# Tail tiles of the routed adapter kernel: output evacuation shared between ScalarE and VectorE, with matching waits on the storing and multiplying engines

A Trainium2 kernel in raw Bass, reviewed for correctness before it was run.

## The reference

~~~python
import numpy as np
import jax
import jax.numpy as jnp
def _softmax(x, axis=-1):
    return jax.nn.softmax(x, axis=axis)
def _gelu(x):
    return jax.nn.gelu(x, approximate=True)
def _silu(x):
    return jax.nn.silu(x)
def _sigmoid(x):
    return jax.nn.sigmoid(x)
def _layernorm(x, axis=-1, eps=1e-05):
    m = jnp.mean(x, axis=axis, keepdims=True)
    v = jnp.var(x, axis=axis, keepdims=True)
    return (x - m) / jnp.sqrt(v + eps)
def _scatter_add(tgt, idx, src, axis=0):
    return tgt.at[idx].add(src)
def _segment_sum(src, seg, n):
    return jax.ops.segment_sum(src, seg, n)
kernel_name = 'mk_cond_resid_d1_seqx_r8_a8d91d'
def setup_inputs(seed: int=0):
    np.random.seed(seed)
    _w = jnp.asarray
    def _rec_inputs():
        import jax
        import jax.numpy as jnp
        _rk = jax.random.key(seed)
        x = -0.000125 + 0.9999 * jax.random.normal(jax.random.fold_in(_rk, 1), (128, 32, 512), jnp.float32)
        _lenS = 32 - jax.random.randint(jax.random.fold_in(_rk, 7), (128,), 0, max(1, 32 // 4) + 1, jnp.int32)
        _lenS2 = 32 - jax.random.randint(jax.random.fold_in(_rk, 8), (128,), 0, max(1, 32 // 4) + 1, jnp.int32)
        itok_B_3_7 = jax.random.randint(jax.random.fold_in(_rk, 11), (128,), 3, 8, jnp.int32)
        return (x, itok_B_3_7)
    x, itok_B_3_7 = _rec_inputs()
    def _L0_cond_setup():
        import jax, jax.numpy as jnp
        import numpy as np
        MAX_LORAS, OUT, IN = (8, 512, 512)
        B, S = (4, 256)
        key = jax.random.key(seed)
        k1, k2, k3 = jax.random.split(key, 3)
        x = jax.random.normal(k1, (B, S, IN), dtype=jnp.float32)
        weight = jax.random.normal(k2, (MAX_LORAS, OUT, IN), dtype=jnp.float32) * 0.02
        adapter_ids = jax.random.randint(k3, (B,), 0, MAX_LORAS, dtype=jnp.int32)
        return {'x': x, 'weight': weight, 'adapter_ids': adapter_ids}
    _L0_cond_all = _L0_cond_setup()
    _L0_cond_in = {k: v for k, v in _L0_cond_all.items() if k in ('weight',)}
    del _L0_cond_all
    return {'x': x, 'itok_B_3_7': itok_B_3_7, 'L0_cond_weight': _L0_cond_in['weight']}
def reference(x, itok_B_3_7, L0_cond_weight):
    import jax
    import jax.numpy as jnp
    def _L0_cond_ref(x, weight, adapter_ids):
        import jax, jax.numpy as jnp
        import numpy as np
        MAX_LORAS, OUT, IN = (8, 512, 512)
        B, S = (4, 256)
        w = weight[adapter_ids]
        return jnp.einsum('bsi,boi->bso', x, w)
    x = x + _L0_cond_ref(x, L0_cond_weight, itok_B_3_7)
    return x
_drawn_inputs = setup_inputs
def setup_inputs(seed=0):
    import zlib
    import numpy as np
    out = dict(_drawn_inputs(seed))
    spreads = {}
    factors = {}
    for name, (base, spread) in spreads.items():
        noise = np.random.default_rng([zlib.crc32(name.encode()), seed]).standard_normal(out[name].shape)
        drawn = base * np.exp(spread * noise) if base else spread * noise
        out[name] = jnp.asarray(drawn.astype(out[name].dtype))
    for name, factor in factors.items():
        out[name] = (out[name] * factor).astype(out[name].dtype)
    return out
~~~

## The kernel before

This version passed the check below.

~~~python
from contextlib import ExitStack
import numpy as np
import concourse.bass as bass
from concourse import mybir
from concourse.alu_op_type import AluOpType as ALU
B, S, D, ADAPTERS = 128, 32, 512, 8
P = 128
SEQS = P // S
MIN_TILES = B // SEQS
FIRST_TILES = 2
MAX_TILES = FIRST_TILES + (B + (ADAPTERS - 1) * (SEQS - 1)) // SEQS
SLOTS = SEQS * MAX_TILES
CHUNKS = D // P
W_PITCH = D + 64
X_BUFS = 10
XT_BUFS = 4
W_BUFS = 2
NEEDED_FROM = (0, 2, 7, 11, 15, 20, 24, 28)
OUT_BANKS = 4
OUT_BUFS = 8
LEAD = XT_BUFS
TAIL_FROM = 31
PAIR = 2
NEXT_SLOTS = 6 * SEQS
FIRST_ADAPTER = ADAPTERS - 1
FIRST_KEY = 2048
POOL_TILE = 3
WARM = 2 * P
WARM_UPS = (8, 1, 7, 3, 6)
FIRST_ORDER = (("hi", "hi", 0), ("hi", "lo", 0), ("hi", "hi", 1), ("hi", "lo", 1), ("hi", "hi", 2), ("lo", "hi", 0),
               ("lo", "hi", 1), ("lo", "hi", 2), ("hi", "lo", 2), ("hi", "hi", 3), ("lo", "hi", 3), ("hi", "lo", 3))
NO_ROW = B * S
TAIL_SLOTS = SLOTS - SEQS * TAIL_FROM
KEY = ADAPTERS
MAX_KEY = B * KEY + ADAPTERS - 1 + FIRST_KEY
IN_TABLE = "the table is written from slots that the program has counted itself, all below this bound"
def routed_adapter_kernel(nc, x_t, ids, w_t, out):
    f32, f32r, bf16, i32 = (mybir.dt.float32, mybir.dt.float32r, mybir.dt.bfloat16, mybir.dt.int32)
    COPY = mybir.ActivationFunctionType.Copy
    SP_ENGINE, ACT_ENGINE, POOL_ENGINE = mybir.EngineType.SP, mybir.EngineType.Activation, mybir.EngineType.Pool
    out_rows = out.rearrange("b s d -> (b s) d")
    ctx = ExitStack()
    with ctx:
        def sb(name, shape, dt):
            return ctx.enter_context(nc.sbuf_tensor(name, shape, dt))
        def ps(name, shape, dt):
            return ctx.enter_context(nc.psum_tensor(name, shape, dt))
        def sem(name):
            return ctx.enter_context(nc.semaphore(name))
        w_hi = sb("w_hi", [P, ADAPTERS, CHUNKS, D], f32r)
        w_lo = sb("w_lo", [P, ADAPTERS, CHUNKS, D], f32r)
        w_raw = [sb(f"w_raw{n}", [P, CHUNKS, D], f32) for n in range(W_BUFS)]
        x_raw = [sb(f"x_raw{n}", [P, SEQS, CHUNKS, S], f32) for n in range(X_BUFS)]
        xt_hi = [sb(f"xt_hi{n}", [P, CHUNKS, SEQS, S], f32r) for n in range(XT_BUFS)]
        xt_lo = [sb(f"xt_lo{n}", [P, CHUNKS, SEQS, S], f32r) for n in range(XT_BUFS)]
        out_tile = [sb(f"out_tile{n}", [P, D], f32) for n in range(OUT_BUFS)]
        row_of = sb("row_of", [P, MAX_TILES], i32)
        at_of = sb("at_of", [1, SLOTS], i32)
        spare = sb("spare", [1, TAIL_SLOTS], f32)
        seq_to = sb("seq_to", [1, TAIL_SLOTS], i32)
        rank_of_tile = sb("rank_of_tile", [1, MAX_TILES], i32)
        tile_count = sb("tile_count", [1, 1], i32)
        tail_count = sb("tail_count", [1, 1], i32)
        identity = sb("identity", [P, CHUNKS, P], f32)
        earlier = sb("earlier", [P, P], bf16)
        ones = nc.const_aps.tensor(1.0, [P, WARM], bf16)
        own_weight = sb("own_weight", [P, 2 * ADAPTERS], f32)
        adapter_no = sb("adapter_no", [P, 2 * ADAPTERS], f32)
        ids_row = sb("ids_row", [1, B], i32)
        from_end = sb("from_end", [1, B], f32)
        first_from_end = sb("first_from_end", [1, B], f32)
        first_at = sb("first_at", [1, FIRST_TILES * SEQS], i32)
        sum_base = sb("sum_base", [1, 2 * ADAPTERS], bf16)
        least_tiles = sb("least_tiles", [P, ADAPTERS], f32)
        place_no = sb("place_no", [P, SLOTS], f32)
        to_end = sb("to_end", [P, P], bf16)
        row_in_seq = sb("row_in_seq", [P, 1], i32)
        row_base = sb("row_base", [P, 1], f32)
        ids_bf = sb("ids_bf", [1, B], bf16)
        own = sb("own", [P, 2 * ADAPTERS], bf16)
        tiles_i = sb("tiles_i", [P, ADAPTERS], i32)
        sorted_key = sb("sorted_key", [1, ADAPTERS], i32)
        masked = sb("masked", [P, ADAPTERS], f32)
        own_key = sb("own_key", [P, 1], f32)
        own_rank = sb("own_rank", [P, 1], f32)
        own_rank_b = sb("own_rank_b", [P, 1], bf16)
        first_tile = sb("first_tile", [P, 1], f32)
        place = sb("place", [P, 1], f32)
        in_slot = sb("in_slot", [P, SLOTS], bf16)
        tiles_f = sb("tiles_f", [1, 1], f32)
        warm = sb("warm", [1, 1], f32)
        out_ps = [ps(f"out_ps{n}", [P, D], f32) for n in range(OUT_BANKS)]
        earlier_ps = ps("earlier_ps", [P, ADAPTERS + 1], f32)
        slot_ps = ps("slot_ps", [P, SLOTS], f32)
        rank_ps = ps("rank_ps", [1, MAX_TILES], f32)
        warm_ps = ps("warm_ps", [P, WARM], f32)
        count_ps = out_ps[OUT_BANKS - 1]
        sums, keys, counts = (count_ps[:, 0:2 * ADAPTERS], count_ps[:, 0:ADAPTERS], count_ps[:, ADAPTERS:2 * ADAPTERS])
        is_own = own[:, ADAPTERS:2 * ADAPTERS]
        ids_ps = earlier_ps[:, ADAPTERS:ADAPTERS + 1]
        ids_row_loaded = sem("ids_row_loaded")
        ids_cast = sem("ids_cast")
        ids_turned = sem("ids_turned")
        constants_ready = sem("constants_ready")
        identity_clean = sem("identity_clean")
        own_ready = sem("own_ready")
        first_found = sem("first_found")
        earlier_counted = sem("earlier_counted")
        counts_ready = sem("counts_ready")
        ranks_ready = sem("ranks_ready")
        slots_ready = sem("slots_ready")
        slots_summed = sem("slots_summed")
        seqs_ready = sem("seqs_ready")
        rows_ready = sem("rows_ready")
        tables_ready = sem("tables_ready")
        route_step = sem("route_step")
        x_loaded = [sem(f"x_loaded{n}") for n in range(X_BUFS)]
        pool_x_loaded = sem("pool_x_loaded")
        w0_loaded = [sem(f"w0_loaded{c}") for c in range(CHUNKS)]
        w1_loaded = [sem(f"w1_loaded{c}") for c in range(CHUNKS)]
        w_loaded = [sem(f"w_loaded{n}") for n in range(W_BUFS)]
        x0_half_ready = sem("x0_half_ready")
        x_hi_ready = sem("x_hi_ready")
        x_lo_ready = sem("x_lo_ready")
        w0_plus_one = sem("w0_plus_one")
        w_plus_one = sem("w_plus_one")
        w_hi_ready = sem("w_hi_ready")
        w_lo_ready = sem("w_lo_ready")
        product_ready = sem("product_ready")
        out_copied = sem("out_copied")
        stored = [sem(f"stored{n}") for n in range(OUT_BUFS)]
        tail_stored = sem("tail_stored")
        all_stored = sem("all_stored")
        CONSTANTS = {"from_end": 1, "adapter_no": 2, "own_weight": 4, "earlier": 7, "sum_base": 8, "to_end": 9, "place_no": 10,
                     "least_tiles": 12, "row_in_seq": 13, "identity": 14}
        def load_rank_0(eng, chunks):
            for c in chunks:
                eng.dma_start(w_raw[0][:, c, :], w_t[FIRST_ADAPTER, c, :, 0:D]).then_inc(w0_loaded[c], 16)
        def wait_w_loaded(eng, rank, c):
            if rank == 0:
                eng.wait_ge(w0_loaded[c], 16)
            elif rank == 1:
                eng.wait_ge(w1_loaded[c], 16)
            else:
                eng.wait_ge(w_loaded[rank % W_BUFS], 16 * (rank // W_BUFS))
        def weight_steps(t):
            if t == NEEDED_FROM[1] - 1:
                return [(1, c) for c in range(CHUNKS)]
            return [(j, c) for j in range(2, ADAPTERS) for c in range(CHUNKS) if t == NEEDED_FROM[j] - 2 + c // 2]
        def weight_loads(t):
            return [j for j in range(2, ADAPTERS) if t == NEEDED_FROM[j] - 5]
        def add_one(eng, j, chunks):
            diagonal = w_raw[j % W_BUFS][:, :, :].rearrange("p c (k o) -> p (c k) o", o=P)[
                :, chunks.start * (CHUNKS + 1):(chunks.stop - 1) * (CHUNKS + 1) + 1:CHUNKS + 1, :]
            return eng.tensor_tensor(diagonal, diagonal, identity[:, chunks, :], ALU.add)
        def values_of(engine, table, columns, highest):
            _, values = nc.values_load_multi_w_load_instructions(
                table[0:1, columns], engines=[engine], min_val=0, max_val=highest,
                skip_runtime_bounds_check_because=IN_TABLE)
            return values
        def load_x(eng, n, m, b, loaded=None):
            eng.dma_start(x_raw[n][:, m, :, :], x_t[bass.ds(b, 1), :, :, :].rearrange("b p c r -> (b p) c r")
                          ).then_inc(x_loaded[n] if loaded is None else loaded, 16)
        def store(eng, n, m, b):
            eng.dma_start(out[bass.ds(b, 1), :, :].rearrange("b s d -> (b s) d"),
                          out_tile[n][S * m:S * m + S, :]).then_inc(tail_stored, 16)
        def conditional(eng, t, tiles):
            return eng.If(tiles > t)
        block = ctx.enter_context(nc.Block())
        @block.sync
        def _(sp):
            sp.dma_start(ids_row[:, :], ids.rearrange("(o b) -> o b", o=1)).then_inc(ids_row_loaded, 16)
            load_rank_0(sp, (1, 3))
            def load_tile(t, values):
                n = t % X_BUFS
                if t >= X_BUFS:
                    sp.wait_ge(x_lo_ready, t - X_BUFS + 1)
                for m, b in enumerate(values):
                    load_x(sp, n, m, b)
            def load_pair(t):
                values = values_of(SP_ENGINE, at_of, slice(SEQS * t, SEQS * (t + PAIR)), B)
                for i in range(PAIR):
                    load_tile(t + i, values[SEQS * i:SEQS * i + SEQS])
            sp.wait_ge(first_found, 1)
            first = values_of(SP_ENGINE, first_at, slice(0, FIRST_TILES * SEQS), B)
            load_tile(0, first[0:2])
            load_tile(1, first[SEQS:2 * SEQS])
            sp.wait_ge(seqs_ready, 1)
            load_tile(2, values_of(SP_ENGINE, at_of, slice(2 * SEQS, 3 * SEQS), B))
            load_pair(4)
            sp.wait_ge(seqs_ready, 2)
            for t in range(NEXT_SLOTS // SEQS, MIN_TILES, PAIR):
                load_pair(t)
            sp.wait_ge(tables_ready, 2)
            tiles = sp.value_load(tile_count[0:1, 0:1], min_val=MIN_TILES, max_val=MAX_TILES)
            for t in range(MIN_TILES, MAX_TILES):
                with conditional(sp, t, tiles):
                    load_tile(t, values_of(SP_ENGINE, at_of, slice(SEQS * t, SEQS * t + SEQS), B))
            tail = values_of(SP_ENGINE, seq_to, slice(0, TAIL_SLOTS // 2), B + TAIL_SLOTS - 1)
            def store_tile(t):
                sp.wait_ge(out_copied, t + 1)
                for m in range(2):
                    store(sp, t % OUT_BUFS, m, tail[2 * (t - TAIL_FROM) + m])
            for t in range(TAIL_FROM, MIN_TILES):
                store_tile(t)
            for t in range(MIN_TILES, MAX_TILES):
                with conditional(sp, t, tiles):
                    store_tile(t)
            tail_tiles = sp.value_load(tail_count[0:1, 0:1], min_val=MIN_TILES - TAIL_FROM, max_val=MAX_TILES - TAIL_FROM)
            sp.wait_ge(tail_stored, tail_tiles * (16 * SEQS))
            sp.sem_inc(all_stored, 1)
        @block.gpsimd
        def _(pool):
            def iota(out_, pattern, base, per_partition):
                nc.gpsimd.iota(out_, pattern, base=base, channel_multiplier=per_partition,
                               allow_small_or_imprecise_dtypes=True).then_inc(constants_ready, 1)
            iota(from_end[:, :], [[-1, B]], B, 0)
            iota(adapter_no[:, :], [[0, 2], [1, ADAPTERS]], 0, 0)
            nc.gpsimd.memset(own_weight[:, 0:ADAPTERS], float(KEY)).then_inc(constants_ready, 1)
            nc.gpsimd.memset(own_weight[:, ADAPTERS:2 * ADAPTERS], 1.0).then_inc(constants_ready, 1)
            iota(sum_base[:, 0:ADAPTERS], [[1, ADAPTERS]], 0, 0)
            nc.gpsimd.memset(sum_base[:, ADAPTERS:2 * ADAPTERS], 1.5).then_inc(constants_ready, 1)
            nc.gpsimd.affine_select(out=earlier[:, :], in_=ones[:, 0:P], compare_op=ALU.is_ge, fill=0.0,
                                    base=-1, pattern=[[1, P]], channel_multiplier=-1).then_inc(constants_ready, 1)
            pool.wait_ge(constants_ready, CONSTANTS["earlier"])
            nc.gpsimd.memset(sum_base[:, FIRST_ADAPTER:FIRST_ADAPTER + 1], float(FIRST_KEY)).then_inc(constants_ready, 1)
            iota(to_end[:, :], [[0, P]], B, -1)
            iota(place_no[:, :], [[1, SLOTS]], 0, 0)
            nc.gpsimd.memset(least_tiles[:, :], 0.0).then_inc(constants_ready, 1)
            pool.wait_ge(constants_ready, CONSTANTS["least_tiles"] - 1)
            nc.gpsimd.memset(least_tiles[:, FIRST_ADAPTER:FIRST_ADAPTER + 1], float(FIRST_TILES)).then_inc(constants_ready, 1)
            nc.gpsimd.iota(row_in_seq[:, :], [[0, 1]], base=0, channel_multiplier=1).then_inc(constants_ready, 1)
            nc.gpsimd.memset(identity[:, :, :], 0.0).then_inc(identity_clean, 1)
            pool.wait_ge(identity_clean, 1)
            nc.gpsimd.affine_select(out=identity[:, :, :], in_=identity[:, :, :], compare_op=ALU.not_equal, fill=1.0,
                                    base=0, pattern=[[0, CHUNKS], [-1, P]], channel_multiplier=1).then_inc(constants_ready, 1)
            pool.wait_ge(constants_ready, CONSTANTS["identity"])
            for c in range(CHUNKS):
                wait_w_loaded(pool, 0, c)
                add_one(nc.gpsimd, 0, slice(c, c + 1)).then_inc(w0_plus_one, 1)
            pool.wait_ge(seqs_ready, 1)
            for m, b in enumerate(values_of(POOL_ENGINE, at_of, slice(POOL_TILE * SEQS, (POOL_TILE + 1) * SEQS), B)):
                load_x(pool, POOL_TILE, m, b, pool_x_loaded)
            pool.wait_ge(rows_ready, 1)
            for t in range(TAIL_FROM):
                n = t % OUT_BUFS
                pool.wait_ge(out_copied, t + 1)
                nc.gpsimd.indirect_dma_start(
                    out=out_rows, out_offset=bass.IndirectOffsetOnAxis(ap=row_of[:, t:t + 1], axis=0),
                    in_=out_tile[n][:, :], in_offset=None,
                    bounds_check=NO_ROW - 1, oob_is_err=False).then_inc(stored[n], 16)
            for n in range(OUT_BUFS):
                pool.wait_ge(stored[n], 16 * ((TAIL_FROM - 1 - n) // OUT_BUFS + 1))
        @block.scalar
        def _(act):
            nc.scalar.activation(warm[:, :], ones[0:1, 0:1], COPY)
            load_rank_0(act, (0, 2))
            act.wait_ge(first_found, 1)
            for m, b in enumerate(values_of(ACT_ENGINE, first_at, slice(2, SEQS), B)):
                load_x(act, 0, m + 2, b)
            def load_rank_1(a, c):
                act.dma_start(w_raw[1][:, c, :], w_t[bass.ds(a, 1), c, :, 0:D].rearrange("a p o -> (a p) o")
                              ).then_inc(w1_loaded[c], 16)
            def load_rank(j):
                n = j % W_BUFS
                k = act.value_load(sorted_key[0:1, j:j + 1], min_val=0, max_val=MAX_KEY)
                act.wait_ge(w_lo_ready, (j - W_BUFS) * CHUNKS + CHUNKS)
                act.dma_start(w_raw[n][:, :, :], w_t[bass.ds(k & (KEY - 1), 1), :, :, 0:D].rearrange("a c p o -> p (a c) o"),
                              cond=k >= KEY, max_dma_last_dim=4 * D).then_inc(w_loaded[n], 16)
            def x_hi_part(t, chunks):
                return nc.scalar.activation(xt_hi[t % XT_BUFS][:, chunks, :, :],
                                            x_raw[t % X_BUFS][:, :, chunks, :].rearrange("p m c r -> p c m r"), COPY)
            def split_x(t):
                if t == POOL_TILE:
                    act.wait_ge(pool_x_loaded, 16 * SEQS)
                else:
                    by_pool = t % X_BUFS == POOL_TILE
                    act.wait_ge(x_loaded[t % X_BUFS], 16 * SEQS * (t // X_BUFS + (not by_pool)))
                if t >= XT_BUFS:
                    act.wait_ge(product_ready, t - XT_BUFS + 1)
                if t == 0:
                    x_hi_part(t, slice(0, CHUNKS // 2)).then_inc(x0_half_ready, 1)
                    x_hi_part(t, slice(CHUNKS // 2, CHUNKS)).then_inc(x_hi_ready, 1)
                else:
                    x_hi_part(t, slice(0, CHUNKS)).then_inc(x_hi_ready, 1)
            def split_weight(j, c):
                if j == 0:
                    act.wait_ge(w0_plus_one, c + 1)
                else:
                    act.wait_ge(w_plus_one, c + 1 if j == 1 else CHUNKS + j - 1)
                nc.scalar.activation(w_hi[:, j, c, :], w_raw[j % W_BUFS][:, c, :], COPY).then_inc(w_hi_ready, 1)
            def copy_out(t):
                n = t % OUT_BUFS
                act.wait_ge(product_ready, t + 1)
                if t >= OUT_BUFS:
                    act.wait_ge(stored[n], 16 * (t // OUT_BUFS))
                nc.scalar.activation(out_tile[n][:, :], out_ps[t % OUT_BANKS][:, :], COPY).then_inc(out_copied, 1)
            def copy_out_and_store(t):
                copy_out(t)
                act.wait_ge(out_copied, t + 1)
                for m in range(2):
                    store(act, t % OUT_BUFS, m + 2, tail[2 * (t - TAIL_FROM) + m])
            split_weight(0, 0)
            split_weight(0, 1)
            split_x(0)
            split_weight(0, 2)
            split_weight(0, 3)
            split_x(1)
            act.wait_ge(ranks_ready, 1)
            second = act.value_load(sorted_key[0:1, 1:2], min_val=0, max_val=MAX_KEY) & (KEY - 1)
            load_rank_1(second, 0)
            split_x(2)
            load_rank_1(second, 1)
            load_rank_1(second, 2)
            split_x(3)
            load_rank_1(second, 3)
            for t in range(MIN_TILES - LEAD):
                copy_out(t)
                split_x(t + LEAD)
                for j, c in weight_steps(t):
                    split_weight(j, c)
                for j in weight_loads(t):
                    load_rank(j)
            act.wait_ge(tables_ready, 2)
            tiles = act.value_load(tile_count[0:1, 0:1], min_val=MIN_TILES, max_val=MAX_TILES)
            tail = values_of(ACT_ENGINE, seq_to, slice(TAIL_SLOTS // 2, TAIL_SLOTS), B + TAIL_SLOTS - 1)
            for t in range(MIN_TILES - LEAD, MAX_TILES):
                if t < TAIL_FROM:
                    copy_out(t)
                elif t < MIN_TILES:
                    copy_out_and_store(t)
                else:
                    with conditional(act, t, tiles):
                        copy_out_and_store(t)
                if t + LEAD < MAX_TILES:
                    with conditional(act, t + LEAD, tiles):
                        split_x(t + LEAD)
        @block.vector
        def _(dve):
            steps = [0]
            def link(ins):
                steps[0] += 1
                ins.then_inc(route_step, 1)
                dve.wait_ge(route_step, steps[0])
            first, rest = slice(FIRST_TILES * SEQS, NEXT_SLOTS), slice(NEXT_SLOTS, SLOTS)
            dve.wait_ge(constants_ready, CONSTANTS["from_end"])
            dve.wait_ge(ids_row_loaded, 16)
            nc.vector.scalar_tensor_tensor(out=first_from_end[:, :], in0=ids_row[:, :], scalar=float(FIRST_ADAPTER),
                                           in1=from_end[:, :], op0=ALU.is_equal, op1=ALU.mult).then_inc(route_step, 1)
            nc.vector.tensor_copy(ids_bf[:, :], ids_row[:, :]).then_inc(ids_cast, 1)
            steps[0] += 1
            dve.wait_ge(route_step, steps[0])
            nc.vector.max(first_at[:, :], first_from_end[:, :]).then_inc(first_found, 1)
            dve.wait_ge(constants_ready, CONSTANTS["own_weight"])
            dve.wait_ge(ids_turned, 1)
            nc.vector.scalar_tensor_tensor(out=own[:, :], in0=adapter_no[:, :], scalar=ids_ps, in1=own_weight[:, :],
                                           op0=ALU.is_equal, op1=ALU.mult).then_inc(own_ready, 1)
            dve.wait_ge(counts_ready, 1)
            nc.vector.tensor_tensor_reduce(out=masked[:, :], in0=keys, in1=is_own, scale=1.0,
                                           scalar=0.0, op0=ALU.mult, op1=ALU.add, accum_out=own_key[:, 0:1]
                                           ).then_inc(route_step, 1)
            dve.wait_ge(constants_ready, CONSTANTS["least_tiles"])
            nc.vector.scalar_tensor_tensor(out=tiles_i[:, :], in0=counts, scalar=1.0 / SEQS, in1=least_tiles[:, :],
                                           op0=ALU.mult, op1=ALU.max).then_inc(route_step, 1)
            steps[0] += 2
            dve.wait_ge(route_step, steps[0])
            nc.vector.scalar_tensor_tensor(out=masked[:, :], in0=keys, scalar=own_key[:, 0:1], in1=tiles_i[:, :],
                                           op0=ALU.is_gt, op1=ALU.mult, accum_out=first_tile[:, 0:1]
                                           ).then_inc(route_step, 1)
            steps[0] += 1
            dve.wait_ge(route_step, steps[0])
            dve.wait_ge(earlier_counted, 1)
            link(nc.vector.tensor_tensor_reduce(out=masked[:, :], in0=earlier_ps[:, 0:ADAPTERS], in1=is_own,
                                                scale=1.0 / SEQS, scalar=first_tile[:, 0:1], op0=ALU.mult, op1=ALU.add,
                                                accum_out=place[:, 0:1]))
            nc.vector.tensor_scalar(in_slot[:, :], place_no[:, :], 1.0 / SEQS, place[:, 0:1], ALU.mult, ALU.is_equal
                                    ).then_inc(slots_ready, 1)
            link(nc.vector.tensor_scalar(masked[:, :], keys, own_key[:, 0:1], None, ALU.is_gt))
            link(nc.vector.tensor_reduce(out=own_rank[:, :], in_=masked[:, :], axis=mybir.AxisListType.X, op=ALU.add))
            nc.vector.tensor_copy(own_rank_b[:, :], own_rank[:, :]).then_inc(slots_ready, 1)
            dve.wait_ge(slots_summed, 1)
            nc.vector.tensor_copy(at_of[0:1, first], slot_ps[0:1, first]).then_inc(seqs_ready, 1)
            def split_weight(j, c):
                dve.wait_ge(w_hi_ready, j * CHUNKS + c + 1)
                nc.vector.tensor_tensor(w_lo[:, j, c, :], w_raw[j % W_BUFS][:, c, :], w_hi[:, j, c, :].bitcast(f32),
                                        ALU.subtract).then_inc(w_lo_ready, 1)
            def split_x(t):
                dve.wait_ge(x_hi_ready, t + 1)
                nc.vector.tensor_tensor(xt_lo[t % XT_BUFS][:, :, :, :],
                                        x_raw[t % X_BUFS][:, :, :, :].rearrange("p m c r -> p c m r"),
                                        xt_hi[t % XT_BUFS][:, :, :, :].bitcast(f32), ALU.subtract).then_inc(x_lo_ready, 1)
            split_weight(0, 0)
            split_weight(0, 1)
            split_x(0)
            split_weight(0, 2)
            split_weight(0, 3)
            nc.vector.max(sorted_key[0:1, :], keys[0:1, :]).then_inc(ranks_ready, 1)
            nc.vector.tensor_copy(at_of[0:1, rest], slot_ps[0:1, rest]).then_inc(seqs_ready, 1)
            dve.wait_ge(slots_summed, 2)
            nc.vector.tensor_copy(rank_of_tile[0:1, :], rank_ps[:, :]).then_inc(tables_ready, 1)
            split_x(1)
            link(nc.vector.tensor_scalar(row_in_seq[:, :], row_in_seq[:, :], S - 1, None, ALU.bitwise_and))
            link(nc.vector.tensor_scalar(row_base[:, :], row_in_seq[:, :], float(NO_ROW), None, ALU.add))
            by_place = slot_ps[:, :].rearrange("p (t m) -> p m t", m=SEQS)
            for m in range(SEQS):
                rows = slice(S * m, S * m + S)
                last = nc.vector.tensor_scalar(row_of[rows, :], by_place[rows, m, :], -float(S),
                                               row_base[rows, 0:1], ALU.mult, ALU.add)
            last.then_inc(rows_ready, 1)
            split_x(2)
            tail = slice(SLOTS - TAIL_SLOTS, SLOTS)
            link(nc.vector.scalar_tensor_tensor(out=spare[0:1, :], in0=slot_ps[0:1, tail], scalar=0.0,
                                                in1=place_no[0:1, 0:TAIL_SLOTS], op0=ALU.is_equal, op1=ALU.mult))
            link(nc.vector.tensor_scalar(spare[0:1, :], spare[0:1, :], float(B), None, ALU.add))
            by_half = seq_to[0:1, :].rearrange("o (h t m) -> o t h m", h=2, m=SEQS // 2)
            link(nc.vector.tensor_tensor(by_half, spare[0:1, :].rearrange("o (t h m) -> o t h m", h=2, m=SEQS // 2),
                                         slot_ps[0:1, tail].rearrange("o (t h m) -> o t h m", h=2, m=SEQS // 2), ALU.subtract))
            link(nc.vector.tensor_reduce(out=tiles_f[0:1, :], in_=tiles_i[0:1, :], axis=mybir.AxisListType.X, op=ALU.add))
            link(nc.vector.tensor_scalar(tail_count[0:1, :], tiles_f[0:1, :], -float(TAIL_FROM), None, ALU.add))
            nc.vector.tensor_copy(tile_count[0:1, :], tiles_f[0:1, :]).then_inc(tables_ready, 1)
            split_x(3)
            for t in range(MIN_TILES - LEAD):
                split_x(t + LEAD)
                for j, c in weight_steps(t):
                    if j == 1 and c == 0:
                        for k in range(CHUNKS):
                            wait_w_loaded(dve, j, k)
                            add_one(nc.vector, j, slice(k, k + 1)).then_inc(w_plus_one, 1)
                    elif c == 0:
                        wait_w_loaded(dve, j, c)
                        add_one(nc.vector, j, slice(0, CHUNKS)).then_inc(w_plus_one, 1)
                    split_weight(j, c)
            dve.wait_ge(tables_ready, 2)
            tiles = dve.value_load(tile_count[0:1, 0:1], min_val=MIN_TILES, max_val=MAX_TILES)
            for t in range(MIN_TILES, MAX_TILES):
                with conditional(dve, t, tiles):
                    split_x(t)
        @block.tensor
        def _(pe):
            def keep_warm(count):
                for _ in range(count):
                    nc.tensor.matmul(warm_ps[:, :], ones[:, 0:P], ones[:, :], start=True, stop=True)
            keep_warm(WARM_UPS[0])
            pe.wait_ge(ids_cast, 1)
            nc.tensor.matmul(ids_ps, ids_bf[:, :], ones[0:1, 0:1], start=True, stop=True).then_inc(ids_turned, 1)
            pe.wait_ge(constants_ready, CONSTANTS["to_end"])
            nc.tensor.matmul(sums, ones[0:1, 0:P], sum_base[:, :], start=True, stop=False)
            keep_warm(WARM_UPS[1])
            pe.wait_ge(own_ready, 1)
            nc.tensor.matmul(sums, ones[:, 0:P], own[:, :], start=False, stop=True).then_inc(counts_ready, 1)
            nc.tensor.matmul(earlier_ps[:, 0:ADAPTERS], earlier[:, :], is_own, start=True, stop=True).then_inc(earlier_counted, 1)
            keep_warm(WARM_UPS[2])
            pe.wait_ge(slots_ready, 1)
            nc.tensor.matmul(slot_ps[:, :], to_end[:, :], in_slot[:, :], start=True, stop=True).then_inc(slots_summed, 1)
            keep_warm(WARM_UPS[3])
            pe.wait_ge(slots_ready, 2)
            nc.tensor.matmul(rank_ps[:, :], own_rank_b[:, :], in_slot[:, :].rearrange("b (t m) -> b m t", m=SEQS)[:, 0, :],
                             start=True, stop=True).then_inc(slots_summed, 1)
            keep_warm(WARM_UPS[4])
            def multiply(t, rank):
                n, k = t % OUT_BANKS, t % XT_BUFS
                lefts, rights = {"hi": xt_hi, "lo": xt_lo}, {"hi": w_hi, "lo": w_lo}
                def product(left, right, c, start, stop):
                    return nc.tensor.matmul(out_ps[n][:, :], lefts[left][k][:, c, :, :].rearrange("p m r -> p (m r)"),
                                            rights[right][:, bass.ds(rank, 1), c, :].rearrange("p a o -> p (a o)"),
                                            start=start, stop=stop)
                if t == 0:
                    for i, (left, right, c) in enumerate(FIRST_ORDER):
                        if right == "lo":
                            pe.wait_ge(w_lo_ready, c + 1)
                        elif left == "hi":
                            pe.wait_ge(w_hi_ready, c + 1)
                            if c == 0:
                                pe.wait_ge(x0_half_ready, 1)
                            elif c == CHUNKS // 2:
                                pe.wait_ge(x_hi_ready, 1)
                        elif c == 0:
                            pe.wait_ge(x_lo_ready, 1)
                        last = product(left, right, c, i == 0, i == len(FIRST_ORDER) - 1)
                    last.then_inc(product_ready, 1)
                    return
                if t >= OUT_BANKS:
                    pe.wait_ge(out_copied, t - OUT_BANKS + 1)
                elif t == OUT_BANKS - 1:
                    pe.wait_ge(ranks_ready, 1)
                pe.wait_ge(w_lo_ready, rank * CHUNKS + CHUNKS)
                pe.wait_ge(x_hi_ready, t + 1)
                for c in range(CHUNKS):
                    product("hi", "hi", c, c == 0, False)
                    product("hi", "lo", c, False, False)
                pe.wait_ge(x_lo_ready, t + 1)
                for c in range(CHUNKS):
                    last = product("lo", "hi", c, False, c == CHUNKS - 1)
                last.then_inc(product_ready, 1)
            def rank_of(t):
                return pe.value_load(rank_of_tile[0:1, t:t + 1], min_val=0, max_val=ADAPTERS - 1)
            multiply(0, 0)
            for t in range(1, FIRST_TILES):
                multiply(t, 0)
            pe.wait_ge(tables_ready, 1)
            for t in range(FIRST_TILES, MIN_TILES):
                multiply(t, rank_of(t))
            pe.wait_ge(tables_ready, 2)
            tiles = pe.value_load(tile_count[0:1, 0:1], min_val=MIN_TILES, max_val=MAX_TILES)
            for t in range(MIN_TILES, MAX_TILES):
                with conditional(pe, t, tiles):
                    multiply(t, rank_of(t))
def kernel(**inputs):
    import concourse.bacc as bacc
    from concourse.bass_utils import run_bass_kernel_spmd
    x = np.asarray(inputs["x"])
    weight = np.asarray(inputs["L0_cond_weight"])
    x_t = np.zeros((B + 1, P, CHUNKS, S), x.dtype)
    x_t[1:] = x.reshape(B, S, CHUNKS, P).transpose(0, 3, 2, 1)[::-1]
    w_t = np.zeros((ADAPTERS, CHUNKS, P, W_PITCH), weight.dtype)
    w_t[:, :, :, :D] = weight.reshape(ADAPTERS, D, CHUNKS, P).transpose(0, 2, 3, 1)
    arrays = {"in_x": x_t, "in_ids": np.ascontiguousarray(inputs["itok_B_3_7"]), "in_weight": w_t}
    nc = bacc.Bacc("TRN2", target_bir_lowering=False, num_devices=1)
    args = [nc.dram_tensor(name, a.shape, mybir.dt.from_np(a.dtype), kind="ExternalInput").ap()
            for name, a in arrays.items()]
    out = nc.dram_tensor("out", (B + TAIL_SLOTS, S, D), mybir.dt.float32, kind="ExternalOutput").ap()
    routed_adapter_kernel(nc, *args, out)
    result = run_bass_kernel_spmd(nc, [arrays], core_ids=[0])
    return np.asarray(result.results[0]["out"])[:B]
~~~

## The change

The last tiles (from `TAIL_FROM` on) leave PSUM in two column halves: ScalarE copies columns 0 to 255 and VectorE copies columns 256 to 511, so each final copy takes about half as long. A new semaphore, `tail_half_copied`, tells both storing engines and TensorE that VectorE's half is out. VectorE runs its half `HALF_LAG` tiles behind its own `split_x` so that the operand pipeline stays fed. SP also computes the final landing count before the tail stores, which takes that work off the kernel's end.

~~~diff
--- before.py
+++ after.py
@@ -20,8 +20,9 @@
 OUT_BUFS = 8
 LEAD = XT_BUFS
 TAIL_FROM = 31
 PAIR = 2
+HALF_LAG = 2
 NEXT_SLOTS = 6 * SEQS
 FIRST_ADAPTER = ADAPTERS - 1
 FIRST_KEY = 2048
 POOL_TILE = 3
@@ -127,8 +128,9 @@
         w_hi_ready = sem("w_hi_ready")
         w_lo_ready = sem("w_lo_ready")
         product_ready = sem("product_ready")
         out_copied = sem("out_copied")
+        tail_half_copied = sem("tail_half_copied")
         stored = [sem(f"stored{n}") for n in range(OUT_BUFS)]
         tail_stored = sem("tail_stored")
         all_stored = sem("all_stored")
         CONSTANTS = {"from_end": 1, "adapter_no": 2, "own_weight": 4, "earlier": 7, "sum_base": 8, "to_end": 9, "place_no": 10,
@@ -196,19 +198,21 @@
             for t in range(MIN_TILES, MAX_TILES):
                 with conditional(sp, t, tiles):
                     load_tile(t, values_of(SP_ENGINE, at_of, slice(SEQS * t, SEQS * t + SEQS), B))
             tail = values_of(SP_ENGINE, seq_to, slice(0, TAIL_SLOTS // 2), B + TAIL_SLOTS - 1)
+            tail_tiles = sp.value_load(tail_count[0:1, 0:1], min_val=MIN_TILES - TAIL_FROM, max_val=MAX_TILES - TAIL_FROM)
+            tail_landings = sp.snap(tail_tiles * (16 * SEQS))
             def store_tile(t):
                 sp.wait_ge(out_copied, t + 1)
+                sp.wait_ge(tail_half_copied, t - TAIL_FROM + 1)
                 for m in range(2):
                     store(sp, t % OUT_BUFS, m, tail[2 * (t - TAIL_FROM) + m])
             for t in range(TAIL_FROM, MIN_TILES):
                 store_tile(t)
             for t in range(MIN_TILES, MAX_TILES):
                 with conditional(sp, t, tiles):
                     store_tile(t)
-            tail_tiles = sp.value_load(tail_count[0:1, 0:1], min_val=MIN_TILES - TAIL_FROM, max_val=MAX_TILES - TAIL_FROM)
-            sp.wait_ge(tail_stored, tail_tiles * (16 * SEQS))
+            sp.wait_ge(tail_stored, tail_landings)
             sp.sem_inc(all_stored, 1)
         @block.gpsimd
         def _(pool):
             def iota(out_, pattern, base, per_partition):
@@ -293,12 +297,14 @@
                 n = t % OUT_BUFS
                 act.wait_ge(product_ready, t + 1)
                 if t >= OUT_BUFS:
                     act.wait_ge(stored[n], 16 * (t // OUT_BUFS))
-                nc.scalar.activation(out_tile[n][:, :], out_ps[t % OUT_BANKS][:, :], COPY).then_inc(out_copied, 1)
+                mine = slice(0, D if t < TAIL_FROM else D // 2)
+                nc.scalar.activation(out_tile[n][:, mine], out_ps[t % OUT_BANKS][:, mine], COPY).then_inc(out_copied, 1)
             def copy_out_and_store(t):
                 copy_out(t)
                 act.wait_ge(out_copied, t + 1)
+                act.wait_ge(tail_half_copied, t - TAIL_FROM + 1)
                 for m in range(2):
                     store(act, t % OUT_BUFS, m + 2, tail[2 * (t - TAIL_FROM) + m])
             split_weight(0, 0)
             split_weight(0, 1)
@@ -431,11 +437,23 @@
                         add_one(nc.vector, j, slice(0, CHUNKS)).then_inc(w_plus_one, 1)
                     split_weight(j, c)
             dve.wait_ge(tables_ready, 2)
             tiles = dve.value_load(tile_count[0:1, 0:1], min_val=MIN_TILES, max_val=MAX_TILES)
-            for t in range(MIN_TILES, MAX_TILES):
-                with conditional(dve, t, tiles):
-                    split_x(t)
+            def copy_half(t):
+                n = t % OUT_BUFS
+                dve.wait_ge(product_ready, t + 1)
+                dve.wait_ge(stored[n], 16 * (t // OUT_BUFS))
+                nc.vector.tensor_copy(out_tile[n][:, D // 2:D], out_ps[t % OUT_BANKS][:, D // 2:D]).then_inc(tail_half_copied, 1)
+            for t in range(TAIL_FROM, MAX_TILES + HALF_LAG):
+                if MIN_TILES <= t < MAX_TILES:
+                    with conditional(dve, t, tiles):
+                        split_x(t)
+                late = t - HALF_LAG
+                if TAIL_FROM <= late < MIN_TILES:
+                    copy_half(late)
+                elif MIN_TILES <= late:
+                    with conditional(dve, late, tiles):
+                        copy_half(late)
         @block.tensor
         def _(pe):
             def keep_warm(count):
                 for _ in range(count):
@@ -480,8 +498,10 @@
                     last.then_inc(product_ready, 1)
                     return
                 if t >= OUT_BANKS:
                     pe.wait_ge(out_copied, t - OUT_BANKS + 1)
+                    if t - OUT_BANKS >= TAIL_FROM:
+                        pe.wait_ge(tail_half_copied, t - OUT_BANKS - TAIL_FROM + 1)
                 elif t == OUT_BANKS - 1:
                     pe.wait_ge(ranks_ready, 1)
                 pe.wait_ge(w_lo_ready, rank * CHUNKS + CHUNKS)
                 pe.wait_ge(x_hi_ready, t + 1)
~~~

## The check

The check is the build for the chip, then a run in the instruction-level simulator with its race detector on. The run must end, and the outputs must be finite and agree with the reference within bounds. The ways it can end:

A. it passes
B. a data race: two accesses to the same memory (SBUF, PSUM or DRAM) that nothing orders, a PSUM bank conflict among them
C. a semaphore race: a wait that different increments can meet, or an increment or clear that is not ordered with a wait and can change what the wait sees
D. deadlock or hang: instructions wait on each other for ever, whether the build finds the cycle, the simulator stops, or the run times out
E. NaN or inf turns up in an output or on the way
F. wrong values: finite, but they differ from the reference by more than the check allows
G. a read of memory that was never written or still holds another tile's data, or an access out of bounds
H. the build refuses the kernel: no space, an operand or instruction that the hardware rules do not allow, or a check of the builder such as low-precision accumulation
I. the chip stops the program with an error

## The review, before the run

Constants: `MIN_TILES` = 32, `MAX_TILES` = 39, `TAIL_FROM` = 31, `OUT_BANKS` = 4, `OUT_BUFS` = 8. The tail is tiles 31 to 38.

**PSUM bank of a tail tile (least trust).** `out_ps[n]` is `[P, D]` f32, which is 2 KiB per partition, exactly one bank.
- ScalarE runs `nc.scalar.activation(out_tile[n][:, mine], out_ps[t % OUT_BANKS][:, mine], COPY)` after `act.wait_ge(product_ready, t + 1)`.
- VectorE runs `nc.vector.tensor_copy(out_tile[n][:, D // 2:D], out_ps[t % OUT_BANKS][:, D // 2:D])` after `dve.wait_ge(product_ready, t + 1)`.
- Both read the same bank on all four quadrants, and one increment releases both. ScalarE waits on `tail_half_copied` only after its own copy. VectorE never waits on `out_copied`. Neither read is ordered before the other.
- For tile 31, VectorE has only `split_x(32)` and `split_x(33)` ahead of `copy_half(31)`. Both can finish before product 31, so the two reads can start together. That simultaneous start is the purpose of the change.
- Disjoint columns do not help. The Trainium skill's page "PSUM — Partial Sum Buffer" counts ScalarE and VectorE on one bank and quadrant as a collision, reads against reads and disjoint columns included.
- The earlier version gave each output bank a single evacuating engine. Its other PSUM readers do not overlap another engine in a bank: TensorE waits on `ranks_ready` before reusing `count_ps`.
- The open question is whether the detector applies the bank rule to two reads or only to pairs with a write.

**TensorE overwriting a bank.** `multiply(35)` is the first to reuse a half-copied bank. It waits for `out_copied` 32 and `tail_half_copied` 35-4-31+1 = 1, so both halves of tile 31 are out. For t from 4 to 34 the previous reader was ScalarE alone. Safe.

**Output buffers.** Tiles 31 to 38 use buffers 7, 0, ..., 6 once each. `copy_half(31)` waits for `stored[7]` ≥ 48, and tiles 7, 15 and 23 give 48. `copy_half(32)` waits for `stored[0]` ≥ 64, from tiles 0, 8, 16 and 24. Tile 38 needs `stored[6]` ≥ 64, from 6, 14, 22 and 30. Each wait is for the full total. Safe.

**Stores.** SP and ScalarE both wait on `out_copied` t+1 and `tail_half_copied` t-30 before a store reads the tile. The two halves cover all 512 columns. Safe.

**Increment counts.** The VectorE loop runs t = 31 to 40, so `late` reaches 38. `copy_half(31)` is unconditional, and 32 to 38 use the same `tiles > late` condition as the other engines. Only VectorE increments `tail_half_copied`, in order.

**Deadlock.** VectorE's order is split 32, split 33, half 31, split 34, half 32, split 35, half 33, and so on.
- ScalarE issues splits 32 to 34 before copy 31, then waits for half 31 before split 35. Half 31 needs split 33, product 31 and the stores of tiles 7, 15 and 23, so it is reachable.
- Split 35 unblocks half 33, for which ScalarE waits only at tile 33.
- Product 35 needs half 31, which precedes split 35 on VectorE.
- With a lag of 2 against a lead of 4 no cycle closes, up to 39 tiles and down to 32.

**SP scalars.** `tail_count` is loaded after the existing `sp.wait_ge(tables_ready, 2)`, and VectorE writes it before that increment. `sp.snap(tail_tiles * (16 * SEQS))` holds the same 64 per tile through the later conditionals, with one or two more live registers. `tail_stored` is still awaited only at its total.

**Operand reuse.** `xt_lo` reuse is still covered by `x_hi_ready`, behind ScalarE's wait on `product_ready`.

**Numerics and shapes.** A plain f32 copy from PSUM to SBUF, [128, 256] on both sides. Values are unchanged and no column is left unwritten.

Chances: A 0.36, B 0.55, C 0.02, D 0.02, E 0.005, F 0.01, G 0.01, H 0.02, I 0.005.

Forecast: B.

## The result

The version failed with a data race.

~~~text
PsumBankConflict: PSUM bank conflict (core 0): DVE READ(out_ps3) and the earlier Activation READ(out_ps3) both use PSUM bank 3, partitions 0-31, and nothing orders them: the earlier instruction is Activation instruction #114 and engine DVE is only synchronized with Activation instructions through #112. Two engines may not access one 2048-byte PSUM bank within the same 32-partition quadrant at the same time, reads included and whether or not their bytes overlap (here partitions 0-127 on Activation and 0-127 on DVE): the bank is one single-ported RAM per partition and the hardware does not arbitrate. On trn2 the NEFF runs to completion and NRT reports TRAINIUM_NC_ERROR_TYPE_PSUM_COLLISION (NRT_EXEC_COMPLETED_WITH_ERR, code 1004), a colliding read can return corrupted data and a colliding Activation or DVE write is mostly dropped; measured for every pairing of a PE write, an Activation read or write and a DVE read or write in one block, clean across quadrants and across banks. Order the two with a semaphore wait, or put them on different banks. (neuron-cc's scheduler fences such pairs, in a pass concourse does not run; Tile serializes the accesses to each PSUM bank.)
Prior Instruction I-2077 : ACT Activation wait:S[stored7]>=48 out=[dt.float32@out_tile7_set:[[512, 128], [1, 256]]] in=[dt.float32@out_ps3_set:[[512, 128], [1, 256]], 0, 1, 0] func=ActivationFunctionType.Copy  update:S[out_copied]++1
Current Instruction I-2474 : DVE TensorCopy wait:S[stored7]>=48 out=[dt.float32@out_tile7_set+256:[[512, 128], [1, 256]]] in=[dt.float32@out_ps3_set+256:[[512, 128], [1, 256]]]  update:S[tail_half_copied]++1
~~~

## The repair

A later version passed the same check. Against the failing version:

~~~diff
--- before.py
+++ after.py
@@ -21,7 +21,6 @@
 LEAD = XT_BUFS
 TAIL_FROM = 31
 PAIR = 2
-HALF_LAG = 2
 NEXT_SLOTS = 6 * SEQS
 FIRST_ADAPTER = ADAPTERS - 1
 FIRST_KEY = 2048
@@ -117,6 +116,7 @@
         route_step = sem("route_step")
         x_loaded = [sem(f"x_loaded{n}") for n in range(X_BUFS)]
         pool_x_loaded = sem("pool_x_loaded")
+        x0_rest_loaded = sem("x0_rest_loaded")
         w0_loaded = [sem(f"w0_loaded{c}") for c in range(CHUNKS)]
         w1_loaded = [sem(f"w1_loaded{c}") for c in range(CHUNKS)]
         w_loaded = [sem(f"w_loaded{n}") for n in range(W_BUFS)]
@@ -129,7 +129,6 @@
         w_lo_ready = sem("w_lo_ready")
         product_ready = sem("product_ready")
         out_copied = sem("out_copied")
-        tail_half_copied = sem("tail_half_copied")
         stored = [sem(f"stored{n}") for n in range(OUT_BUFS)]
         tail_stored = sem("tail_stored")
         all_stored = sem("all_stored")
@@ -199,11 +198,8 @@
                 with conditional(sp, t, tiles):
                     load_tile(t, values_of(SP_ENGINE, at_of, slice(SEQS * t, SEQS * t + SEQS), B))
             tail = values_of(SP_ENGINE, seq_to, slice(0, TAIL_SLOTS // 2), B + TAIL_SLOTS - 1)
-            tail_tiles = sp.value_load(tail_count[0:1, 0:1], min_val=MIN_TILES - TAIL_FROM, max_val=MAX_TILES - TAIL_FROM)
-            tail_landings = sp.snap(tail_tiles * (16 * SEQS))
             def store_tile(t):
                 sp.wait_ge(out_copied, t + 1)
-                sp.wait_ge(tail_half_copied, t - TAIL_FROM + 1)
                 for m in range(2):
                     store(sp, t % OUT_BUFS, m, tail[2 * (t - TAIL_FROM) + m])
             for t in range(TAIL_FROM, MIN_TILES):
@@ -211,7 +207,8 @@
             for t in range(MIN_TILES, MAX_TILES):
                 with conditional(sp, t, tiles):
                     store_tile(t)
-            sp.wait_ge(tail_stored, tail_landings)
+            tail_tiles = sp.value_load(tail_count[0:1, 0:1], min_val=MIN_TILES - TAIL_FROM, max_val=MAX_TILES - TAIL_FROM)
+            sp.wait_ge(tail_stored, tail_tiles * (16 * SEQS))
             sp.sem_inc(all_stored, 1)
         @block.gpsimd
         def _(pool):
@@ -261,7 +258,7 @@
             load_rank_0(act, (0, 2))
             act.wait_ge(first_found, 1)
             for m, b in enumerate(values_of(ACT_ENGINE, first_at, slice(2, SEQS), B)):
-                load_x(act, 0, m + 2, b)
+                load_x(act, 0, m + 2, b, x0_rest_loaded)
             def load_rank_1(a, c):
                 act.dma_start(w_raw[1][:, c, :], w_t[bass.ds(a, 1), c, :, 0:D].rearrange("a p o -> (a p) o")
                               ).then_inc(w1_loaded[c], 16)
@@ -271,22 +268,25 @@
                 act.wait_ge(w_lo_ready, (j - W_BUFS) * CHUNKS + CHUNKS)
                 act.dma_start(w_raw[n][:, :, :], w_t[bass.ds(k & (KEY - 1), 1), :, :, 0:D].rearrange("a c p o -> p (a c) o"),
                               cond=k >= KEY, max_dma_last_dim=4 * D).then_inc(w_loaded[n], 16)
-            def x_hi_part(t, chunks):
-                return nc.scalar.activation(xt_hi[t % XT_BUFS][:, chunks, :, :],
-                                            x_raw[t % X_BUFS][:, :, chunks, :].rearrange("p m c r -> p c m r"), COPY)
+            def x_hi_part(t, chunks, seqs=slice(0, SEQS)):
+                return nc.scalar.activation(xt_hi[t % XT_BUFS][:, chunks, seqs, :],
+                                            x_raw[t % X_BUFS][:, seqs, chunks, :].rearrange("p m c r -> p c m r"), COPY)
+            def split_x0():
+                ours, others = slice(2, SEQS), slice(0, 2)
+                act.wait_ge(x0_rest_loaded, 32)
+                x_hi_part(0, slice(0, CHUNKS), ours)
+                act.wait_ge(x_loaded[0], 32)
+                x_hi_part(0, slice(0, CHUNKS // 2), others).then_inc(x0_half_ready, 1)
+                x_hi_part(0, slice(CHUNKS // 2, CHUNKS), others).then_inc(x_hi_ready, 1)
             def split_x(t):
                 if t == POOL_TILE:
                     act.wait_ge(pool_x_loaded, 16 * SEQS)
                 else:
-                    by_pool = t % X_BUFS == POOL_TILE
-                    act.wait_ge(x_loaded[t % X_BUFS], 16 * SEQS * (t // X_BUFS + (not by_pool)))
+                    elsewhere = {0: 2, POOL_TILE: SEQS}.get(t % X_BUFS, 0)
+                    act.wait_ge(x_loaded[t % X_BUFS], 16 * (SEQS * (t // X_BUFS + 1) - elsewhere))
                 if t >= XT_BUFS:
                     act.wait_ge(product_ready, t - XT_BUFS + 1)
-                if t == 0:
-                    x_hi_part(t, slice(0, CHUNKS // 2)).then_inc(x0_half_ready, 1)
-                    x_hi_part(t, slice(CHUNKS // 2, CHUNKS)).then_inc(x_hi_ready, 1)
-                else:
-                    x_hi_part(t, slice(0, CHUNKS)).then_inc(x_hi_ready, 1)
+                x_hi_part(t, slice(0, CHUNKS)).then_inc(x_hi_ready, 1)
             def split_weight(j, c):
                 if j == 0:
                     act.wait_ge(w0_plus_one, c + 1)
@@ -298,17 +298,15 @@
                 act.wait_ge(product_ready, t + 1)
                 if t >= OUT_BUFS:
                     act.wait_ge(stored[n], 16 * (t // OUT_BUFS))
-                mine = slice(0, D if t < TAIL_FROM else D // 2)
-                nc.scalar.activation(out_tile[n][:, mine], out_ps[t % OUT_BANKS][:, mine], COPY).then_inc(out_copied, 1)
+                nc.scalar.activation(out_tile[n][:, :], out_ps[t % OUT_BANKS][:, :], COPY).then_inc(out_copied, 1)
             def copy_out_and_store(t):
                 copy_out(t)
                 act.wait_ge(out_copied, t + 1)
-                act.wait_ge(tail_half_copied, t - TAIL_FROM + 1)
                 for m in range(2):
                     store(act, t % OUT_BUFS, m + 2, tail[2 * (t - TAIL_FROM) + m])
             split_weight(0, 0)
             split_weight(0, 1)
-            split_x(0)
+            split_x0()
             split_weight(0, 2)
             split_weight(0, 3)
             split_x(1)
@@ -438,21 +436,9 @@
                     split_weight(j, c)
             dve.wait_ge(tables_ready, 2)
             tiles = dve.value_load(tile_count[0:1, 0:1], min_val=MIN_TILES, max_val=MAX_TILES)
-            def copy_half(t):
-                n = t % OUT_BUFS
-                dve.wait_ge(product_ready, t + 1)
-                dve.wait_ge(stored[n], 16 * (t // OUT_BUFS))
-                nc.vector.tensor_copy(out_tile[n][:, D // 2:D], out_ps[t % OUT_BANKS][:, D // 2:D]).then_inc(tail_half_copied, 1)
-            for t in range(TAIL_FROM, MAX_TILES + HALF_LAG):
-                if MIN_TILES <= t < MAX_TILES:
-                    with conditional(dve, t, tiles):
-                        split_x(t)
-                late = t - HALF_LAG
-                if TAIL_FROM <= late < MIN_TILES:
-                    copy_half(late)
-                elif MIN_TILES <= late:
-                    with conditional(dve, late, tiles):
-                        copy_half(late)
+            for t in range(MIN_TILES, MAX_TILES):
+                with conditional(dve, t, tiles):
+                    split_x(t)
         @block.tensor
         def _(pe):
             def keep_warm(count):
@@ -499,8 +485,6 @@
                     return
                 if t >= OUT_BANKS:
                     pe.wait_ge(out_copied, t - OUT_BANKS + 1)
-                    if t - OUT_BANKS >= TAIL_FROM:
-                        pe.wait_ge(tail_half_copied, t - OUT_BANKS - TAIL_FROM + 1)
                 elif t == OUT_BANKS - 1:
                     pe.wait_ge(ranks_ready, 1)
                 pe.wait_ge(w_lo_ready, rank * CHUNKS + CHUNKS)
~~~

## Which parts matter

Each of these was run through the same check:

- only the part of the repair at lines 301 to 306 (from `mine = slice(0, D if t < TAIL_FROM else D // 2)`) of the failing version: failed with a data race, as before
- the repair without its part at lines 132 to 206 (from `tail_half_copied = sem("tail_half_copied")`) of the failing version: deadlocked ("DeadlockException: Deadlock detected! / simulate(): machine quiescent with 5 timeline(s) still parked — deadlock: /   core 0 I-4883: parked on SemWait { wait: SyncWait { sync_type: semaphore, id: 97, ant_name: Some("barrier_Pool_Activation_PE_DVE_SP_release"), wait_mode: sem_ge_imm, wait_value: Some(1), wait_reg: None }, receive_overhead_ns: 4 }")

## Why

**The fault.** Two engines read the same PSUM bank, and nothing orders the reads. Each `out_ps[n]` is `[P, D]` f32. That is 512 × 4 = 2048 bytes per partition, one whole bank. For tail tiles the change divides the columns of that bank:

- ScalarE: `mine = slice(0, D if t < TAIL_FROM else D // 2)`, then the activation on `out_ps[t % OUT_BANKS][:, mine]`, after `act.wait_ge(product_ready, t + 1)`.
- VectorE: `nc.vector.tensor_copy(out_tile[n][:, D // 2:D], out_ps[t % OUT_BANKS][:, D // 2:D])`, after `dve.wait_ge(product_ready, t + 1)`.

Dividing by columns leaves both engines on all 128 partitions of one bank. The same `product_ready` value releases both.

**The tile.** Both printed instructions carry `S[stored7]>=48`. The wait is `stored[t % 8] >= 16 * (t // 8)`, so t % 8 = 7 and t // 8 = 3. That is tile 31, and 31 % 4 = 3 gives `out_ps3`.

**Why nothing orders them.** On ScalarE the code order is copy 30, `split_x(34)`, copy 31. On VectorE it is `split_x(32)`, `split_x(33)`, `copy_half(31)`. The newest ScalarE work VectorE can have waited for through its splits is `x_hi_ready` 34, which ScalarE raises before copy 31. `product_ready` 32 depends only on earlier ScalarE work too: `out_copied` 28, `x_hi_ready` 32 and the weight splits. `stored[7]` ≥ 48 follows GpSimd's store of tile 23, which follows `out_copied` 24. VectorE never waits on `out_copied`. ScalarE waits on `tail_half_copied` only after its own copy. Hence the tool finds VectorE synchronized through #112 while the other read is #114.

**What the repair does.** It drops the shared evacuation. Removing `copy_half` from VectorE takes away the second reader, which cures the conflict rather than hiding it. Restoring the full-width `out_tile[n][:, :]` copy on ScalarE is then needed so that columns 256 to 511 are written. The waits on `tail_half_copied` in SP, ScalarE and TensorE must go as well, because nothing raises that semaphore any more.

**The runs of parts.** With only ScalarE's part applied, VectorE still reads half of the bank, and the check still reports a data race. That run's message is not printed. ScalarE's part alone is therefore no cure.

The repair without the part at lines 132 to 206 deadlocked. In that version SP's `store_tile(31)` waits on `out_copied` and then runs `sp.wait_ge(tail_half_copied, t - TAIL_FROM + 1)`, which needs 1. The only increment stood in VectorE's `copy_half`, which that version lacks. So SP waits for an increment that no instruction makes, and never reaches the end of its block. The one parked instruction printed is at the `barrier_Pool_Activation_PE_DVE_SP_release` wait, which fits engines waiting for SP. The other four parked timelines are not printed.

**Unrelated lines.** `x0_rest_loaded`, `split_x0`, the `seqs` argument of `x_hi_part` and `elsewhere` change how tile 0 is loaded and split, and with it the load counts awaited for the later tiles in that buffer. None touches `out_ps`. Where SP loads `tail_count` has no bearing on the conflict either.

**Smaller repairs, not run.** `dve.wait_ge(out_copied, t + 1)` in `copy_half` would order the two reads, but the halves would then run one after the other. Dividing by partitions, 0 to 63 on one engine and 64 to 127 on the other, would put them in different quadrants, which the tool message calls clean. A larger `HALF_LAG` is no way out. At 3, half 31 comes behind `split_x(34)`, which ScalarE still issues before copy 31, so the reads stay unordered. From 4 on it comes behind `split_x(35)`, which on ScalarE follows the wait for half 31, so a cycle closes whenever tile 35 exists.

**Not settled.** The failing run stopped at this conflict, so the rest of the shared tail was never exercised to its end. No run isolates the removal of VectorE's `copy_half` from the other parts.

## On a chip

Yes, when the two copies overlap in time, which the shared release by `product_ready` invites. The Trainium skill's page "PSUM — Partial Sum Buffer" reports ScalarE and VectorE reads of one bank and quadrant, disjoint columns included, raising `PSUM_COLLISION` in every measured execute of its overlapping streams, with status 1004 and mostly wrong data for colliding readers. This kernel itself was not run on a chip.

## The review in hindsight

The review was right in letter and cause. The deciding step was to compute that `[P, D]` f32 fills exactly one bank, to place both halves in that bank on all quadrants, and then to look for an edge between them: "VectorE never waits on `out_copied`. Neither read is ordered before the other." Its count that only `split_x(32)` and `split_x(33)` precede `copy_half(31)` picks out the tile in the tool's report, since `stored7` ≥ 48 is tile 31.

One weak point is the 0.36 left on passing. It rested on "whether the detector applies the bank rule to two reads or only to pairs with a write", although the page it cited counts reads against reads as a collision. The tool message says "reads included".

A small gap: it said the two reads can start together without tracing the indirect waits there. That the `x_hi_ready` values VectorE waits on are raised before copy 31 appears only under Deadlock ("ScalarE issues splits 32 to 34 before copy 31"). That step, with the same for `product_ready` 32 and `stored[7]` ≥ 48, rules out an indirect ordering. Its findings on deadlock, store waits and buffer reuse were not contradicted, but the run ended before they could be confirmed.

## What to carry to other kernels

When a change divides the evacuation of a PSUM tile between two engines, check the bank and the 32-partition quadrants, not the bytes: reads of disjoint columns in one bank and quadrant by two engines still collide when they overlap in time. Look for a wait by which one reader follows the other; a shared wait on the producer gives none. The tool message reports accesses in different quadrants or different banks as clean, so check the partition range and bank of each access. When backing out such a change, remove every wait on its semaphore together with the increment, or the remaining waiter hangs.
